# A change to a kernel

A Trainium2 kernel in raw Bass. Each change is traced through the code before it is run; then its result is given, and at the end why.

## The inputs

From the reference program:

~~~python
kernel_name = 'mk_adj_preln_d2_adj_r2_d075bb'
_drawn_inputs = setup_inputs
def setup_inputs(seed: int=0):
    np.random.seed(seed)
    _w = jnp.asarray
    def _rec_inputs():
        import jax
        import jax.numpy as jnp
        _gk = jax.random.key(seed)
        x = -0.0005207 + 1.001 * jax.random.normal(jax.random.fold_in(_gk, 1), (8192, 128), jnp.float32)
        _a = jax.random.bernoulli(jax.random.fold_in(_gk, 2), 0.000244141, (8192, 8192))
        _a = jnp.logical_or(_a, jnp.swapaxes(_a, -1, -2))
        _a = jnp.logical_or(_a, jnp.eye(8192, dtype=bool))
        adj = _a.astype(jnp.int32)
        return (x, adj)
    x, adj = _rec_inputs()
    def _L0_gnn_setup():
        import jax, jax.numpy as jnp
        import numpy as np
        N = 4096
        D_IN = 128
        D_OUT = 128
        ALPHA = 0.2
        key = jax.random.key(seed)
        k_x, k_adj, k_w, k_a1, k_a2 = jax.random.split(key, 5)
        xx = jax.random.normal(k_x, (N, D_IN), dtype=jnp.float32)
        adj_hat = jax.random.randint(k_adj, (N, N), 0, 2, dtype=jnp.int32)
        weight = jax.random.normal(k_w, (D_IN, D_OUT), dtype=jnp.float32) * (1.0 / np.sqrt(D_IN))
        weight_a1 = jax.random.normal(k_a1, (D_OUT, 1), dtype=jnp.float32) * (1.0 / np.sqrt(D_OUT))
        weight_a2 = jax.random.normal(k_a2, (D_OUT, 1), dtype=jnp.float32) * (1.0 / np.sqrt(D_OUT))
        return {'xx': xx, 'adj_hat': adj_hat, 'weight': weight, 'weight_a1': weight_a1, 'weight_a2': weight_a2}
    _L0_gnn_all = _L0_gnn_setup()
    _L0_gnn_in = {k: v for k, v in _L0_gnn_all.items() if k in ('weight', 'weight_a1', 'weight_a2')}
    del _L0_gnn_all
    def _L1_gnn_setup():
        import jax, jax.numpy as jnp
        import numpy as np
        N = 3072
        IN_DIM = 128
        OUT_DIM = 128
        NUM_HEADS = 4
        HEAD_DIM = OUT_DIM // NUM_HEADS
        NEG_SLOPE = 0.2
        key = jax.random.key(seed)
        k_x, k_adj, k_W, k_a = jax.random.split(key, 4)
        x = jax.random.normal(k_x, (N, IN_DIM), dtype=jnp.float32)
        adj = jax.random.randint(k_adj, (N, N), 0, 2, dtype=jnp.int32)
        W = jax.random.normal(k_W, (IN_DIM, OUT_DIM), dtype=jnp.float32) / np.sqrt(IN_DIM)
        a = jax.random.normal(k_a, (2 * HEAD_DIM,), dtype=jnp.float32) / np.sqrt(2 * HEAD_DIM)
        return {'x': x, 'adj': adj, 'W': W, 'a': a}
    _L1_gnn_all = _L1_gnn_setup()
    _L1_gnn_in = {k: v for k, v in _L1_gnn_all.items() if k in ('W', 'a')}
    del _L1_gnn_all
    return {'x': x, 'adj': adj, 'L0_gnn_weight': _L0_gnn_in['weight'], 'L0_gnn_weight_a1': _L0_gnn_in['weight_a1'], 'L0_gnn_weight_a2': _L0_gnn_in['weight_a2'], 'L1_gnn_W': _L1_gnn_in['W'], 'L1_gnn_a': _L1_gnn_in['a']}
def setup_inputs(seed=0):
    import zlib
    import numpy as np
    out = dict(_drawn_inputs(seed))
    spreads = {}
    factors = {}
    for name, (base, spread) in spreads.items():
        noise = np.random.default_rng([zlib.crc32(name.encode()), seed]).standard_normal(out[name].shape)
        drawn = base * np.exp(spread * noise) if base else spread * noise
        out[name] = jnp.asarray(drawn.astype(out[name].dtype))
    for name, factor in factors.items():
        out[name] = (out[name] * factor).astype(out[name].dtype)
    return out
~~~

## The kernel

This version passes the check below. Parts that the changes do not touch are left out, as marked.

~~~python
from contextlib import ExitStack
import concourse.bass as bass
from concourse import mybir
P = 128
D = 128
HEADS = (1, 4)
MAXH = max(HEADS)
F_DST = D
F_SRC = D + MAXH
GROW = D + MAXH
WIDTH = D + 2 * MAXH
FOUND = 8
CHUNKS = 8
RING = 4
QUARTERS = 4
PER_Q = CHUNKS // QUARTERS
SLOTS = 16
ALWAYS = 7
LAG = 4
SLOPE = 0.2
EPS = 1e-5
BIG = 1e30
MASKED = -1e30
ALU = mybir.AluOpType
ACT = mybir.ActivationFunctionType
# ... lines 26 to 28 left out
AX = mybir.AxisListType.X
class Count:
    def __init__(self):
        self.base = 0
        self.n = 0
    def inc(self):
        self.n += 1
        return self.base + self.n
    def now(self):
        return self.base + self.n
def build(nc, x, adj, w0, w0_a1, w0_a2, w1, a1h, out):
    N = x.shape[0]
    NT = N // P
    NG = NT // 2
    CH = N // CHUNKS
    QC = N // QUARTERS
    HD = D // HEADS[1]
    assert x.shape[1] == D and NG % 2 == 0 and NG >= LAG + 4 and LAG % 2 == 0
    tables = [nc.dram_tensor(f"table{layer}", [N, GROW], F32).ap() for layer in range(2)]
    x_pt = x.rearrange("(t p) d -> p t d", p=P)
    out_pt = out.rearrange("(t p) d -> p t d", p=P)
    table_pt = [t.rearrange("(t p) d -> p t d", p=P) for t in tables]
    adj_tq = adj.rearrange("(g s p) (q k c) -> g s q p k c", s=2, p=P, q=QUARTERS, k=PER_Q)
    with ExitStack() as ctx:
        def sb(name, shape, dt=F32):
            return ctx.enter_context(nc.sbuf_tensor(name, shape, dt))
        def bank(name):
            return ctx.enter_context(nc.psum_tensor(name, [P, 512], F32))
        def sem(name):
            return ctx.enter_context(nc.semaphore(name))
        ring = sb("ring", [P, RING, PER_Q, CH + FOUND], I32)
        x_sb = sb("x_sb", [P, NT, D])
        tab = sb("tab", [P, NT, WIDTH])
        gath = sb("gath", [P, 2, 2, SLOTS, GROW])
# ... lines 63 to 66 left out
        ident = sb("ident", [P, P])
        ones_i = sb("ones_i", [P, FOUND], I32)
        ones_f = sb("ones_f", [P, P])
        eps_col = sb("eps_col", [P, 1])
# ... lines 71 to 75 left out
        h_sb = sb("h_sb", [P, 2, D])
        ht_sb = sb("ht_sb", [P, 2, D])
# ... lines 78 to 92 left out
        own = sb("own", [P, 2, D])
        stats = sb("stats", [P, 2, 6])
        stats_all = sb("stats_all", [P, NT, 6])
        mean_var = sb("mean_var", [P, 2, 2])
        var_all = sb("var_all", [P, NT])
        diff_all = sb("diff_all", [P, NT])
        std = sb("std", [P, NT])
        rstd = sb("rstd", [P, NT])
        shift = sb("shift", [P, NT])
# ... lines 102 to 105 left out
        ps_t = bank("ps_t")
        ps_h = bank("ps_h")
        ps_n = bank("ps_n")
        ps_sum = [bank(f"ps_sum{b}") for b in range(2)]
# ... lines 110 to 112 left out
        x_loaded = sem("x_loaded")
# ... lines 114 to 125 left out
        vec_done = sem("vec_done")
        dve_passed = sem("dve_passed")
        var_ready = sem("var_ready")
        std_ready = sem("std_ready")
        ln_ready = sem("ln_ready")
# ... lines 131 to 134 left out
        tab_ready = sem("tab_ready")
        table_stored = sem("table_stored")
# ... lines 137 to 150 left out
        flag_ready = sem("flag_ready")
        out_stored = sem("out_stored")
        PARTS = ((0, 4), (4, 8), (8, 12), (12, 16), (16, 17))
        WPARTS = len(PARTS)
        def both(g):
            return bass.ds(2 * g, 2)
        def own_f(column, heads, g):
            return tab[:, both(g), column:column + heads]
        block = ctx.enter_context(nc.Block())
        @block.sync
        def _(sp):
            sp.dma_start(w_ext[:, 0, 0:D], w0).then_inc(weights_loaded, 16)
            sp.dma_start(w_ext[:, 1, 0:D], w1).then_inc(weights_loaded, 16)
            sp.dma_start(x_sb[:, :, :], x_pt).then_inc(x_loaded, 16)
            def load_pair(g, first):
                for j in range(2 * QUARTERS):
                    slot = j % RING
                    if not (first and j < RING):
                        sp.wait_ge(adj_scanned, 2 * QUARTERS * g + j - RING + 1)
                    sp.dma_start(ring[:, slot, :, 0:CH],
                                 adj_tq[g, j // QUARTERS, j % QUARTERS]).then_inc(adj_landed[slot], 16)
            load_pair(0, True)
            with sp.Fori(1, NG) as g:
                load_pair(g, False)
            sp.wait_ge(flag_ready, 1)
            dense = sp.value_load(dense_flag[0:1, 0:1])
            with sp.If(dense > 0):
                pass
            with sp.Else():
                with sp.Fori(0, NG) as g:
                    sp.wait_ge(x1_ready, NG + g + 1)
                    sp.dma_start(out_pt[:, both(g), :], x_sb[:, both(g), :]).then_inc(out_stored, 16)
            sp.wait_ge(out_stored, 16 * NG)
        @block.gpsimd
        def _(pool):
            nc.gpsimd.memset(a_cols[:, :, :], 0.0).then_inc(a_cleared, 1)
            nc.gpsimd.memset(ident[:, :], 0.0).then_inc(ident_ready, 1)
            pool.wait_ge(ident_ready, 1)
            nc.gpsimd.affine_select(out=ident[:, :], in_=ident[:, :], compare_op=ALU.not_equal, fill=1.0, base=0,
                                    pattern=[[-1, P]], channel_multiplier=1).then_inc(consts_ready, 1)
            nc.gpsimd.iota(chunk_base[:, :, :, :], [[0, 2], [-CH, CHUNKS], [0, FOUND]], base=N,
                           channel_multiplier=0, allow_small_or_imprecise_dtypes=True).then_inc(consts_ready, 1)
            nc.gpsimd.iota(self_key[:, :], [[-P, NT]], base=N, channel_multiplier=-1,
                           allow_small_or_imprecise_dtypes=True).then_inc(consts_ready, 1)
            landed = [pool.alloc_register(f"landed{b}") for b in range(2)]
            for b in range(2):
                pool.reg_mov(landed[b], 0)
            def pair_landed(b):
                pool.wait_ge(slot_landed[b], pool.snap(landed[b]))
                pool.sem_inc(rows_gathered, 1)
            def gather_pair(layer, g, b, buffer_used, previous):
                u = layer * NG + g
                pool.wait_ge(idx_ready, u + 1)
                if buffer_used:
                    pool.wait_ge(sums_ready, u - 1)
                if layer == 0:
                    pool.wait_ge(slots_counted, g + 1)
                pool.wait_ge(table_stored, 16 * NG * (layer + 1))
                slots = [pool.value_load(n_slots[0:1, bass.ds(2 * g + s, 1)]) for s in range(2)]
                for s in range(2):
                    for k in range(SLOTS):
                        if s == 0 and k == 2 and previous:
                            pair_landed(1 - b)
                        def gather():
                            nc.gpsimd.indirect_dma_start(
                                gath[:, b, s, k, :], None, tables[layer],
                                bass.IndirectOffsetOnAxis(ap=idx_buf[b][:, s * SLOTS + k:s * SLOTS + k + 1], axis=0),
                                bounds_check=N - 1, oob_is_err=False).then_inc(slot_landed[b], 16)
                            pool.reg_add(landed[b], landed[b], 16)
                        if k < ALWAYS:
                            gather()
                        else:
                            with pool.If(slots[s] > k):
                                gather()
            def gather_layer(layer):
                gather_pair(layer, 0, 0, layer > 0, False)
                gather_pair(layer, 1, 1, layer > 0, True)
                with pool.Fori(1, NG // 2) as d:
                    for b in range(2):
                        gather_pair(layer, 2 * d + b, b, True, True)
                pair_landed(1)
            gather_layer(0)
            pool.wait_ge(flag_ready, 1)
            dense = pool.value_load(dense_flag[0:1, 0:1])
            with pool.If(dense > 0):
                pass
            with pool.Else():
                gather_layer(1)
        @block.scalar
        def _(act):
            act.wait_ge(a_cleared, 1)
            act.dma_start(a_cols[:, 0, 0:1], w0_a2).then_inc(a_loaded, 16)
            act.dma_start(a_cols[:, 0, MAXH:MAXH + 1], w0_a1).then_inc(a_loaded, 16)
            for h in range(HEADS[1]):
                rows = slice(h * HD, (h + 1) * HD)
                act.dma_start(a_cols[rows, 1, h:h + 1], a1h[HD:2 * HD, :]).then_inc(a_loaded, 16)
                act.dma_start(a_cols[rows, 1, MAXH + h:MAXH + h + 1], a1h[0:HD, :]).then_inc(a_loaded, 16)
            act.wait_ge(wt_in_psum, 1)
            nc.scalar.activation(w_t[:, :, :], pt2, ACT.Copy).then_inc(wt_copied, 1)
            act.wait_ge(wa_in_psum, 1)
            nc.scalar.activation(w_ext[:, :, D:WIDTH], ph2[:, :, 0:2 * MAXH], ACT.Copy).then_inc(w_ext_ready, 1)
            act.wait_ge(var_ready, 1)
            act.wait_ge(dve_consts, 1)
            nc.scalar.activation(std[:, :], var_all[:, :], ACT.Sqrt, bias=eps_col[:, 0:1]).then_inc(std_ready, 1)
            def relu_pair(layer, g, peeled):
                u = layer * NG + g
                act.wait_ge(ln_ready, 1 if layer == 0 else g + 2)
                if not peeled:
                    act.wait_ge(ht_in_psum, u)
                for s in range(2):
                    t = bass.ds(2 * g + s, 1)
                    done = nc.scalar.activation(h_sb[:, s, :], x_sb[:, t, :], ACT.Relu, bias=shift[:, t],
                                                scale=rstd[:, t])
                done.then_inc(h_ready, 1)
            def copy_ht(layer, g, peeled):
                u = layer * NG + g
                act.wait_ge(ht_in_psum, u + 1)
                if not peeled:
                    act.wait_ge(hw_in_psum, u)
                nc.scalar.activation(ht_sb[:, :, :], pt2, ACT.Copy).then_inc(ht_copied, 1)
            def copy_table(layer, g):
                u = layer * NG + g
                act.wait_ge(hw_in_psum, u + 1)
                nc.scalar.activation(tab[:, both(g), :], ph2, ACT.Copy).then_inc(tab_ready, 1)
            def store_table(layer, g):
                act.wait_ge(tab_ready, layer * NG + g + 1)
                act.dma_start(table_pt[layer][:, both(g), :], tab[:, both(g), 0:GROW]).then_inc(table_stored, 16)
            relu_pair(0, 0, True)
            copy_ht(0, 0, True)
            relu_pair(0, 1, False)
            copy_table(0, 0)
            with act.Fori(1, NG - 1) as g:
                copy_ht(0, g, False)
                relu_pair(0, g + 1, False)
                store_table(0, g - 1)
                copy_table(0, g)
            copy_ht(0, NG - 1, False)
            store_table(0, NG - 2)
            copy_table(0, NG - 1)
            store_table(0, NG - 1)
            def exps(layer, a):
                heads = HEADS[layer]
                act.wait_ge(scores_ready, layer * NG + a + 1)
                nc.scalar.activation(score[:, :, 0:heads, :], score[:, :, 0:heads, :], ACT.Exp).then_inc(exps_ready, 1)
            def weigh(a, b):
                act.wait_ge(probs_ready, a + 1)
                for s in range(2):
                    for first, end in PARTS:
                        for k in range(first, end):
                            rows = gath[:, b, s, k, 0:D] if k < SLOTS else None
                            if k < SLOTS:
                                done = nc.scalar.activation(rows, rows, ACT.Copy, scale=prob[:, s, 0, k:k + 1])
                            else:
                                done = nc.scalar.activation(own[:, s, :], tab[:, bass.ds(2 * a + s, 1), 0:D], ACT.Copy,
                                                            scale=prob[:, s, 0, k:k + 1])
                        done.then_inc(weighted, 1)
            def stream_step(a, b, steady):
                if steady or a >= 2:
                    relu_pair(1, a - 2, False)
                    copy_ht(1, a - 2, False)
                    copy_table(1, a - 2)
                if steady or a < NG:
                    exps(0, a)
                    if steady or a >= 1:
                        act.wait_ge(sums_ready, a)
                    weigh(a, b)
                if steady or a >= 2:
                    store_table(1, a - 2)
                if steady or 1 <= a <= NG:
                    act.wait_ge(var_ready, a + 1)
                    nc.scalar.activation(std[:, 0:2], mean_var[:, :, 1], ACT.Sqrt, bias=eps_col[:, 0:1])\
                        .then_inc(std_ready, 1)
            for a in range(2):
                stream_step(a, a % 2, False)
            with act.Fori(1, NG // 2) as d:
                for b in range(2):
                    stream_step(2 * d + b, b, True)
            for a in range(NG, NG + 2):
                stream_step(a, a % 2, False)
            act.wait_ge(flag_ready, 1)
            dense = act.value_load(dense_flag[0:1, 0:1])
            with act.If(dense > 0):
                pass
            with act.Else():
                with act.Fori(0, NG) as a:
                    exps(1, a)
        @block.tensor
        def _(pe):
            pe.wait_ge(consts_ready, 3)
            pe.wait_ge(weights_loaded, 32)
            for layer in range(2):
                done = nc.tensor.transpose(pt2[:, layer, :], w_ext[:, layer, 0:D], ident[:, :])
            done.then_inc(wt_in_psum, 1)
            pe.wait_ge(wt_copied, 1)
            pe.wait_ge(a_loaded, 16 * (2 + 2 * HEADS[1]))
            for layer in range(2):
                done = nc.tensor.matmul(ph2[:, layer, 0:2 * MAXH], w_t[:, layer, :], a_cols[:, layer, :],
                                        start=True, stop=True)
            done.then_inc(wa_in_psum, 1)
            pe.wait_ge(w_ext_ready, 1)
            pe.wait_ge(dve_consts, 1)
            def turn(layer, g, peeled):
                u = layer * NG + g
                pe.wait_ge(h_ready, u + 1)
                if not peeled:
                    pe.wait_ge(ht_copied, u)
                for s in range(2):
                    done = nc.tensor.transpose(pt2[:, s, :], h_sb[:, s, :], ident[:, :])
                done.then_inc(ht_in_psum, 1)
            def project(layer, g, peeled):
                u = layer * NG + g
                pe.wait_ge(ht_copied, u + 1)
                if not peeled:
                    pe.wait_ge(tab_ready, u)
                for s in range(2):
                    done = nc.tensor.matmul(ph2[:, s, :], ht_sb[:, s, :], w_ext[:, layer, :], start=True, stop=True)
                done.then_inc(hw_in_psum, 1)
            def sum_rows(layer, a, b, buffer_used):
                u = layer * NG + a
                if buffer_used:
                    pe.wait_ge(x1_ready, u - 1)
                for s in range(2):
                    for part, (first, end) in enumerate(PARTS):
                        pe.wait_ge(weighted, WPARTS * (2 * u + s) + part + 1)
                        for k in range(first, end):
                            rows = gath[:, b, s, k, 0:D] if k < SLOTS else own[:, s, :]
                            done = nc.tensor.matmul(sum2[b][:, s, :], ident[:, :], rows, start=(k == 0),
                                                    stop=(k == SLOTS))
                done.then_inc(sums_ready, 1)
            def count_used(g):
                pe.wait_ge(keys_ready, g + 1)
                nc.tensor.matmul(ps_n[0:1, 0:2 * SLOTS], ones_f[:, 0:1], keys[:, :, :], start=True, stop=True)\
                    .then_inc(used_in_psum, 1)
            turn(0, 0, True)
            project(0, 0, True)
            with pe.Fori(1, NG) as g:
                turn(0, g, False)
                project(0, g, False)
            def stream_step(g, b, steady):
                if steady or g - LAG >= 2:
                    turn(1, g - LAG - 2, False)
                    project(1, g - LAG - 2, False)
                if steady or 0 <= g - LAG < NG:
                    sum_rows(0, g - LAG, b, steady or g - LAG >= 2)
                if steady or 1 <= g <= NG:
                    count_used(g - 1)
            for g in range(LAG + 2):
                stream_step(g, g % 2, False)
# ... lines 399 to 401 left out
            for g in range(NG, NG + LAG + 2):
                stream_step(g, g % 2, False)
            pe.wait_ge(flag_in, 1)
            nc.tensor.matmul(ps_n[0:1, 64:65], ones_f[:, 0:1], any_flag[:, :], start=True, stop=True)\
                .then_inc(flag_summed, 1)
            pe.wait_ge(flag_ready, 1)
            dense = pe.value_load(dense_flag[0:1, 0:1])
            with pe.If(dense > 0):
                pass
            with pe.Else():
                with pe.Fori(0, NG // 2) as d:
                    for b in range(2):
                        sum_rows(1, 2 * d + b, b, True)
        @block.vector
        def _(dve):
            steps = Count()
            nc.vector.memset(ring[:, :, :, CH:CH + FOUND], 1)
            nc.vector.memset(ones_i[:, :], 1)
            nc.vector.memset(ones_f[:, :], 1.0)
            nc.vector.memset(last_found[:, :, :], float(N))
            nc.vector.memset(gath[:, :, :, :, :], 0.0)
            nc.vector.memset(eps_col[:, :], EPS).then_inc(dve_consts, 1)
            dve.wait_ge(dve_consts, 1)
            dve.wait_ge(x_loaded, 16)
            with dve.Fori(0, NT) as t:
                nc.vector.bn_stats(stats_all[:, bass.ds(t, 1), :], x_sb[:, bass.ds(t, 1), :]).then_inc(vec_done, 1)
            steps.n = NT
            dve.wait_ge(vec_done, steps.now())
            me, mo, ve, vo = (stats_all[:, :, i] for i in (1, 4, 2, 5))
            nc.vector.tensor_tensor(shift[:, :], me, mo, ALU.add)
            nc.vector.tensor_tensor(diff_all[:, :], me, mo, ALU.subtract).then_inc(vec_done, 1)
            nc.vector.tensor_tensor(var_all[:, :], ve, vo, ALU.add)
            dve.wait_ge(vec_done, steps.inc())
            nc.vector.scalar_tensor_tensor(diff_all[:, :], diff_all[:, :], 0.25, diff_all[:, :], ALU.mult, ALU.mult)\
                .then_inc(vec_done, 1)
            dve.wait_ge(vec_done, steps.inc())
            nc.vector.scalar_tensor_tensor(var_all[:, :], var_all[:, :], 1.0 / D, diff_all[:, :], ALU.mult, ALU.add)\
                .then_inc(var_ready, 1)
            dve.wait_ge(std_ready, 1)
            nc.vector.reciprocal(rstd[:, :], std[:, :]).then_inc(vec_done, 1)
            dve.wait_ge(vec_done, steps.inc())
            nc.vector.scalar_tensor_tensor(shift[:, :], shift[:, :], -0.5, rstd[:, :], ALU.mult, ALU.mult)\
                .then_inc(ln_ready, 1)
            dve.wait_ge(ln_ready, 1)
            def scan(g, b, j):
                quarter, c = divmod(j, PER_Q)
                slot, s = quarter % RING, quarter // QUARTERS
                if c == 0:
                    dve.wait_ge(adj_landed[slot], 16 * (2 * QUARTERS // RING * g + quarter // RING + 1))
                    dve.sem_inc(dve_passed, 1)
                ins = nc.vector.max_index(found[:, b, s, j % CHUNKS, :], ones_i[:, :], ring[:, slot, c, :])
                if c == PER_Q - 1:
                    ins.then_inc(adj_scanned, 1)
            def add_parts(layer, a, b):
                heads = HEADS[layer]
                dve.wait_ge(rows_gathered, layer * NG + a + 1)
                f_src = own_f(F_SRC, heads, a)
                f_dst = gath[:, b, :, :, F_DST:F_DST + heads].rearrange("p s k h -> p s h k")
                nc.vector.tensor_tensor(score[:, :, 0:heads, 0:SLOTS], f_dst,
                                        f_src.unsqueeze(3).to_broadcast([P, 2, heads, SLOTS]), ALU.add)
                nc.vector.tensor_tensor(score[:, :, 0:heads, SLOTS], own_f(F_DST, heads, a), f_src, ALU.add)\
                    .then_inc(vec_done, 1)
                return steps.inc()
            def leaky(layer, after):
                e = score[:, :, 0:HEADS[layer], :]
                dve.wait_ge(vec_done, after)
                nc.vector.scalar_tensor_tensor(e, e, SLOPE, e, ALU.mult, ALU.max).then_inc(vec_done, 1)
                return steps.inc()
            def mask(layer, a, after):
                heads = HEADS[layer]
                e = score[:, :, 0:heads, :]
                dve.wait_ge(vec_done, after)
                nc.vector.tensor_tensor(e, e, pen[:, both(a), :].unsqueeze(2).to_broadcast([P, 2, heads, SLOTS + 1]),
                                        ALU.add).then_inc(vec_done, 1)
                return steps.inc()
            def row_max(layer, after):
                heads = HEADS[layer]
                dve.wait_ge(vec_done, after)
                nc.vector.tensor_reduce(top[:, :, 0:heads], score[:, :, 0:heads, :], AX, ALU.max).then_inc(vec_done, 1)
                return steps.inc()
            def minus_max(layer, after):
                heads = HEADS[layer]
                e = score[:, :, 0:heads, :]
                dve.wait_ge(vec_done, after)
                nc.vector.tensor_tensor(e, e, top[:, :, 0:heads].unsqueeze(3).to_broadcast([P, 2, heads, SLOTS + 1]),
                                        ALU.subtract).then_inc(scores_ready, 1)
            def row_total(layer, a):
                heads = HEADS[layer]
                dve.wait_ge(exps_ready, layer * NG + a + 1)
                nc.vector.tensor_reduce(total[:, :, 0:heads], score[:, :, 0:heads, :], AX, ALU.add)\
                    .then_inc(vec_done, 1)
                return steps.inc()
            def invert(layer, after):
                heads = HEADS[layer]
                dve.wait_ge(vec_done, after)
                nc.vector.reciprocal(inv[:, :, 0:heads], total[:, :, 0:heads]).then_inc(vec_done, 1)
                return steps.inc()
            def normalise(layer, a, after, buffer_used):
                heads = HEADS[layer]
                dve.wait_ge(vec_done, after)
                if buffer_used:
                    dve.wait_ge(weighted, 2 * WPARTS * (layer * NG + a))
                nc.vector.tensor_tensor(prob[:, :, 0:heads, :], score[:, :, 0:heads, :],
                                        inv[:, :, 0:heads].unsqueeze(3).to_broadcast([P, 2, heads, SLOTS + 1]),
                                        ALU.mult).then_inc(probs_ready, 1)
            def residual(layer, c, b):
                u = layer * NG + c
                dve.wait_ge(sums_ready, u + 1)
                rows = x_sb[:, both(c), :]
                nc.vector.tensor_tensor(rows, sum2[b], rows, ALU.add).then_inc(x1_ready, 1)
            def give_indices(layer, g, b):
                nc.vector.tensor_copy(idx_buf[b][:, :].rearrange("p (s k) -> p s k", s=2),
                                      idx_all[:, both(g), :]).then_inc(idx_ready, 1)
            def stream_step(g, b, steady):
                def has(pair):
                    return steady or 0 <= pair < NG
# ... lines 518 to 651 left out
                if listing:
# ... lines 653 to 656 left out
                    nc.vector.tensor_scalar(pen[:, both(g - 1), 0:SLOTS], keys[:, :, :], 0.0, MASKED, ALU.is_equal,
                                            ALU.mult).then_inc(vec_done, 1)
                    steps.inc()
                if scanning:
                    scan(g, b, 12)
                if listing:
                    dve.wait_ge(vec_done, after_flag)
                    nc.vector.tensor_scalar(pen[:, both(g - 1), SLOTS], self_flag[:, both(g - 1)], 0.0, MASKED,
                                            ALU.is_equal, ALU.mult).then_inc(vec_done, 1)
                    steps.inc()
                if scanning:
                    scan(g, b, 13)
                if listing:
                    nc.vector.tensor_reduce(keys_sum[:, both(g - 1)], keys[:, :, :], AX, ALU.add).then_inc(vec_done, 1)
                    steps.inc()
                if has(a + 2):
# ... lines 673 to 679 left out
            with dve.Fori((LAG + 2) // 2, NG // 2) as d:
                STEPS = 21
# ... lines 682 to 687 left out
            for g in range(NG, NG + LAG + 2):
                stream_step(g, g % 2, False)
            dve.wait_ge(vec_done, steps.now())
            nc.vector.tensor_reduce(row_flag[:, 0:1], last_found[:, :, :].rearrange("p s c -> p (s c)"), AX, ALU.min)
            nc.vector.tensor_tensor(flags[:, 0, :], cand_sum[:, :], keys_sum[:, :], ALU.not_equal)
            nc.vector.tensor_tensor(flags[:, 1, :], pen[:, :, 0], pen[:, :, SLOTS], ALU.add).then_inc(vec_done, 1)
            dve.wait_ge(vec_done, steps.inc())
            nc.vector.tensor_scalar(row_flag[:, 2:3], row_flag[:, 0:1], float(CH), None, ALU.is_lt)
            nc.vector.tensor_reduce(row_flag[:, 1:2], flags[:, 0, :], AX, ALU.max)
            nc.vector.tensor_scalar(flags[:, 2, :], flags[:, 1, :], 1.5 * MASKED, None, ALU.is_lt)\
                .then_inc(vec_done, 1)
            dve.wait_ge(vec_done, steps.inc())
            nc.vector.tensor_reduce(row_flag[:, 3:4], flags[:, 2, :], AX, ALU.max).then_inc(vec_done, 1)
            dve.wait_ge(vec_done, steps.inc())
            nc.vector.tensor_reduce(any_flag[:, :], row_flag[:, 1:4], AX, ALU.max).then_inc(flag_in, 1)
            dve.wait_ge(flag_summed, 1)
            nc.vector.tensor_copy(dense_flag[0:1, 0:1], ps_n[0:1, 64:65]).then_inc(flag_ready, 1)
            dve.wait_ge(flag_ready, 1)
            def list_step(a, b, first, last):
                after = add_parts(1, a, b)
                if not last:
# ... lines 709 to 730 left out
                            rows = tab[:, bass.ds(2 * a + s, 1), 0:D].rearrange("p o (h d) -> p (o h) d", h=HEADS[1])
                            w = prob[:, s, :, SLOTS]
                            nc.vector.tensor_tensor(own[:, s, :].rearrange("p (h d) -> p h d", h=HEADS[1]), rows,
                                                    w.unsqueeze(2).to_broadcast([P, HEADS[1], HD]), ALU.mult)\
                                .then_inc(weighted, 1)
            dense = dve.value_load(dense_flag[0:1, 0:1])
            with dve.If(dense > 0):
                pass
            with dve.Else():
                give_indices(1, 0, 0)
                give_indices(1, 1, 1)
                L1_STEPS = 6
                before = steps.n
                list_step(0, 0, True, False)
                list_step(1, 1, False, False)
                assert steps.n == before + 2 * L1_STEPS, steps.n - before
# ... lines 747 to 756 left out
def kernel(x, adj, L0_gnn_weight, L0_gnn_weight_a1, L0_gnn_weight_a2, L1_gnn_W, L1_gnn_a):
# ... lines 758 to 767 left out
    args = [nc.dram_tensor(n, a.shape, mybir.dt.from_np(a.dtype), kind="ExternalInput").ap()
            for n, a in arrays.items()]
    out = nc.dram_tensor("out", arrays["x"].shape, F32, kind="ExternalOutput").ap()
# ... lines 771 to 774 left out
~~~

## The check

Each version is built for the chip and then run in the instruction-level simulator with its race detector on. The run must end, and the outputs must be finite and agree with the reference within bounds. A version can fail by a data race, a semaphore race, a deadlock, NaN or inf, wrong values, a read of memory that it has not written, or a refusal by the build. The simulator fills memory that was never written with NaN and refuses most reads of bytes that still belong to an earlier tile.

## Change 1, to the kernel above

~~~diff
--- before.py
+++ after.py
@@ -156,6 +156,29 @@
             return bass.ds(2 * g, 2)
         def own_f(column, heads, g):
             return tab[:, both(g), column:column + heads]
+        PASSES = [(layer, slice(h * (D // heads), (h + 1) * (D // heads)))
+                  for layer, heads in enumerate(HEADS) for h in range(heads)]
+        DENSE_STEPS = 8
+        d_adj_int = ring[:, :, :, :].rearrange("p a b c -> p (a b c)")[:, 0:N]
+        d_pen = d_adj_int.bitcast(F32)
+        d_score = gath[:, :, :, :, :].rearrange("p a b c d -> p (a b c d)")[:, 0:N]
+        d_f_dst = x_sb[:, :, :].rearrange("p t d -> p (t d)")
+        adj_t = adj.rearrange("(t p) c -> t p c", p=P)
+        d_top = sb("d_top", [P, 1])
+        d_total = sb("d_total", [P, 1])
+        d_adj_landed = sem("d_adj_landed")
+        d_rest_landed = sem("d_rest_landed")
+        d_diag_ready = sem("d_diag_ready")
+        d_spread = sem("d_spread")
+        d_scores_ready = sem("d_scores_ready")
+        d_exps_ready = sem("d_exps_ready")
+        d_probs_ready = sem("d_probs_ready")
+        d_block_ready = sem("d_block_ready")
+        d_turned = sem("d_turned")
+        d_turned_copied = sem("d_turned_copied")
+        d_sum_ready = sem("d_sum_ready")
+        d_out_ready = sem("d_out_ready")
+        pe_passed = sem("pe_passed")
         block = ctx.enter_context(nc.Block())
         @block.sync
         def _(sp):
@@ -175,12 +198,27 @@
             sp.wait_ge(flag_ready, 1)
             dense = sp.value_load(dense_flag[0:1, 0:1])
             with sp.If(dense > 0):
-                pass
+                for layer in range(2):
+                    source = (x_pt, out_pt)[layer]
+                    sp.dma_start(x_sb[:, :, :], source).then_inc(x_loaded, 16)
+                    for n, (_, cols) in enumerate(PASSES):
+                        if PASSES[n][0] != layer:
+                            continue
+                        with sp.Fori(0, NT) as t:
+                            tile = n * NT + t
+                            sp.wait_ge(d_out_ready, tile)
+                            sp.dma_start(d_adj_int, adj_t[t]).then_inc(d_adj_landed, 16)
+                            sp.dma_start(own[:, 1, 0:cols.stop - cols.start], source[:, bass.ds(t, 1), cols])\
+                                .then_inc(d_rest_landed, 16)
+                            sp.wait_ge(d_out_ready, tile + 1)
+                            sp.dma_start(out_pt[:, bass.ds(t, 1), cols], own[:, 0, 0:cols.stop - cols.start])\
+                                .then_inc(out_stored, 16)
+                            sp.wait_ge(out_stored, 16 * (tile + 1))
             with sp.Else():
                 with sp.Fori(0, NG) as g:
                     sp.wait_ge(x1_ready, NG + g + 1)
                     sp.dma_start(out_pt[:, both(g), :], x_sb[:, both(g), :]).then_inc(out_stored, 16)
-            sp.wait_ge(out_stored, 16 * NG)
+                sp.wait_ge(out_stored, 16 * NG)
         @block.gpsimd
         def _(pool):
             nc.gpsimd.memset(a_cols[:, :, :], 0.0).then_inc(a_cleared, 1)
@@ -233,7 +271,7 @@
             pool.wait_ge(flag_ready, 1)
             dense = pool.value_load(dense_flag[0:1, 0:1])
             with pool.If(dense > 0):
-                pass
+                pool.wait_ge(flag_ready, 1)
             with pool.Else():
                 gather_layer(1)
         @block.scalar
@@ -252,9 +290,8 @@
             act.wait_ge(var_ready, 1)
             act.wait_ge(dve_consts, 1)
             nc.scalar.activation(std[:, :], var_all[:, :], ACT.Sqrt, bias=eps_col[:, 0:1]).then_inc(std_ready, 1)
-            def relu_pair(layer, g, peeled):
-                u = layer * NG + g
-                act.wait_ge(ln_ready, 1 if layer == 0 else g + 2)
+            def relu_pair(u, g, normed, peeled=False):
+                act.wait_ge(ln_ready, normed)
                 if not peeled:
                     act.wait_ge(ht_in_psum, u)
                 for s in range(2):
@@ -262,31 +299,29 @@
                     done = nc.scalar.activation(h_sb[:, s, :], x_sb[:, t, :], ACT.Relu, bias=shift[:, t],
                                                 scale=rstd[:, t])
                 done.then_inc(h_ready, 1)
-            def copy_ht(layer, g, peeled):
-                u = layer * NG + g
+            def copy_ht(u, peeled=False):
                 act.wait_ge(ht_in_psum, u + 1)
                 if not peeled:
                     act.wait_ge(hw_in_psum, u)
                 nc.scalar.activation(ht_sb[:, :, :], pt2, ACT.Copy).then_inc(ht_copied, 1)
-            def copy_table(layer, g):
-                u = layer * NG + g
+            def copy_table(u, g):
                 act.wait_ge(hw_in_psum, u + 1)
                 nc.scalar.activation(tab[:, both(g), :], ph2, ACT.Copy).then_inc(tab_ready, 1)
             def store_table(layer, g):
                 act.wait_ge(tab_ready, layer * NG + g + 1)
                 act.dma_start(table_pt[layer][:, both(g), :], tab[:, both(g), 0:GROW]).then_inc(table_stored, 16)
-            relu_pair(0, 0, True)
-            copy_ht(0, 0, True)
-            relu_pair(0, 1, False)
+            relu_pair(0, 0, 1, True)
+            copy_ht(0, True)
+            relu_pair(1, 1, 1)
             copy_table(0, 0)
             with act.Fori(1, NG - 1) as g:
-                copy_ht(0, g, False)
-                relu_pair(0, g + 1, False)
+                copy_ht(g)
+                relu_pair(g + 1, g + 1, 1)
                 store_table(0, g - 1)
-                copy_table(0, g)
-            copy_ht(0, NG - 1, False)
+                copy_table(g, g)
+            copy_ht(NG - 1)
             store_table(0, NG - 2)
-            copy_table(0, NG - 1)
+            copy_table(NG - 1, NG - 1)
             store_table(0, NG - 1)
             def exps(layer, a):
                 heads = HEADS[layer]
@@ -306,9 +341,9 @@
                         done.then_inc(weighted, 1)
             def stream_step(a, b, steady):
                 if steady or a >= 2:
-                    relu_pair(1, a - 2, False)
-                    copy_ht(1, a - 2, False)
-                    copy_table(1, a - 2)
+                    relu_pair(NG + a - 2, a - 2, a)
+                    copy_ht(NG + a - 2)
+                    copy_table(NG + a - 2, a - 2)
                 if steady or a < NG:
                     exps(0, a)
                     if steady or a >= 1:
@@ -330,7 +365,23 @@
             act.wait_ge(flag_ready, 1)
             dense = act.value_load(dense_flag[0:1, 0:1])
             with act.If(dense > 0):
-                pass
+                for layer in range(2):
+                    act.wait_ge(var_ready, 1 + NG + layer + 1)
+                    nc.scalar.activation(std[:, :], var_all[:, :], ACT.Sqrt, bias=eps_col[:, 0:1])\
+                        .then_inc(std_ready, 1)
+                    with act.Fori(0, NG) as g:
+                        u = (2 + layer) * NG + g
+                        relu_pair(u, g, 1 + NG + layer + 1)
+                        copy_ht(u)
+                        copy_table(u, g)
+                    for n in range(len(PASSES)):
+                        if PASSES[n][0] != layer:
+                            continue
+                        with act.Fori(0, NT) as t:
+                            tile = n * NT + t
+                            act.wait_ge(d_scores_ready, tile + 1)
+                            nc.scalar.activation(d_score, d_score, ACT.Exp, bias=d_top[:, 0:1])\
+                                .then_inc(d_exps_ready, 1)
             with act.Else():
                 with act.Fori(0, NG) as a:
                     exps(1, a)
@@ -349,16 +400,14 @@
             done.then_inc(wa_in_psum, 1)
             pe.wait_ge(w_ext_ready, 1)
             pe.wait_ge(dve_consts, 1)
-            def turn(layer, g, peeled):
-                u = layer * NG + g
+            def turn(u, peeled=False):
                 pe.wait_ge(h_ready, u + 1)
                 if not peeled:
                     pe.wait_ge(ht_copied, u)
                 for s in range(2):
                     done = nc.tensor.transpose(pt2[:, s, :], h_sb[:, s, :], ident[:, :])
                 done.then_inc(ht_in_psum, 1)
-            def project(layer, g, peeled):
-                u = layer * NG + g
+            def project(layer, u, peeled=False):
                 pe.wait_ge(ht_copied, u + 1)
                 if not peeled:
                     pe.wait_ge(tab_ready, u)
@@ -381,15 +430,15 @@
                 pe.wait_ge(keys_ready, g + 1)
                 nc.tensor.matmul(ps_n[0:1, 0:2 * SLOTS], ones_f[:, 0:1], keys[:, :, :], start=True, stop=True)\
                     .then_inc(used_in_psum, 1)
-            turn(0, 0, True)
+            turn(0, True)
             project(0, 0, True)
             with pe.Fori(1, NG) as g:
-                turn(0, g, False)
-                project(0, g, False)
+                turn(g)
+                project(0, g)
             def stream_step(g, b, steady):
                 if steady or g - LAG >= 2:
-                    turn(1, g - LAG - 2, False)
-                    project(1, g - LAG - 2, False)
+                    turn(NG + g - LAG - 2)
+                    project(1, NG + g - LAG - 2)
                 if steady or 0 <= g - LAG < NG:
                     sum_rows(0, g - LAG, b, steady or g - LAG >= 2)
                 if steady or 1 <= g <= NG:
@@ -407,7 +456,33 @@
             pe.wait_ge(flag_ready, 1)
             dense = pe.value_load(dense_flag[0:1, 0:1])
             with pe.If(dense > 0):
-                pass
+                for layer in range(2):
+                    with pe.Fori(0, NG) as g:
+                        u = (2 + layer) * NG + g
+                        turn(u)
+                        project(layer, u)
+                    for n, (_, cols) in enumerate(PASSES):
+                        if PASSES[n][0] != layer:
+                            continue
+                        with pe.Fori(0, NT) as t:
+                            pe.wait_ge(d_diag_ready, n * NT + t + 1)
+                            nc.tensor.matmul(ps_h[:, 0:P], ones_f[:, :], h_sb[:, 0, :], start=True, stop=True)\
+                                .then_inc(d_spread, 1)
+                        with pe.Fori(0, NT) as t:
+                            tile = n * NT + t
+                            def block(j, first, last):
+                                pe.wait_ge(d_block_ready, tile * NT + j + 1)
+                                pe.sem_inc(pe_passed, 1)
+                                nc.tensor.transpose(ps_t[:, 0:P], h_sb[:, 1, :], ident[:, :])\
+                                    .then_inc(d_turned, 1)
+                                pe.wait_ge(d_turned_copied, tile * NT + j + 1)
+                                pe.sem_inc(pe_passed, 1)
+                                return nc.tensor.matmul(ps_sum[0][:, 0:cols.stop - cols.start], ht_sb[:, 0, :],
+                                                        tab[:, bass.ds(j, 1), cols], start=first, stop=last)
+                            block(0, True, False)
+                            with pe.Fori(1, NT - 1) as j:
+                                block(j, False, False)
+                            block(NT - 1, False, True).then_inc(d_sum_ready, 1)
             with pe.Else():
                 with pe.Fori(0, NG // 2) as d:
                     for b in range(2):
@@ -422,27 +497,29 @@
             nc.vector.memset(gath[:, :, :, :, :], 0.0)
             nc.vector.memset(eps_col[:, :], EPS).then_inc(dve_consts, 1)
             dve.wait_ge(dve_consts, 1)
-            dve.wait_ge(x_loaded, 16)
-            with dve.Fori(0, NT) as t:
-                nc.vector.bn_stats(stats_all[:, bass.ds(t, 1), :], x_sb[:, bass.ds(t, 1), :]).then_inc(vec_done, 1)
-            steps.n = NT
-            dve.wait_ge(vec_done, steps.now())
-            me, mo, ve, vo = (stats_all[:, :, i] for i in (1, 4, 2, 5))
-            nc.vector.tensor_tensor(shift[:, :], me, mo, ALU.add)
-            nc.vector.tensor_tensor(diff_all[:, :], me, mo, ALU.subtract).then_inc(vec_done, 1)
-            nc.vector.tensor_tensor(var_all[:, :], ve, vo, ALU.add)
-            dve.wait_ge(vec_done, steps.inc())
-            nc.vector.scalar_tensor_tensor(diff_all[:, :], diff_all[:, :], 0.25, diff_all[:, :], ALU.mult, ALU.mult)\
-                .then_inc(vec_done, 1)
-            dve.wait_ge(vec_done, steps.inc())
-            nc.vector.scalar_tensor_tensor(var_all[:, :], var_all[:, :], 1.0 / D, diff_all[:, :], ALU.mult, ALU.add)\
-                .then_inc(var_ready, 1)
-            dve.wait_ge(std_ready, 1)
-            nc.vector.reciprocal(rstd[:, :], std[:, :]).then_inc(vec_done, 1)
-            dve.wait_ge(vec_done, steps.inc())
-            nc.vector.scalar_tensor_tensor(shift[:, :], shift[:, :], -0.5, rstd[:, :], ALU.mult, ALU.mult)\
-                .then_inc(ln_ready, 1)
-            dve.wait_ge(ln_ready, 1)
+            def norm_all(times, loads):
+                dve.wait_ge(x_loaded, 16 * loads)
+                with dve.Fori(0, NT) as t:
+                    nc.vector.bn_stats(stats_all[:, bass.ds(t, 1), :], x_sb[:, bass.ds(t, 1), :]).then_inc(vec_done, 1)
+                steps.n += NT
+                dve.wait_ge(vec_done, steps.now())
+                me, mo, ve, vo = (stats_all[:, :, i] for i in (1, 4, 2, 5))
+                nc.vector.tensor_tensor(shift[:, :], me, mo, ALU.add)
+                nc.vector.tensor_tensor(diff_all[:, :], me, mo, ALU.subtract).then_inc(vec_done, 1)
+                nc.vector.tensor_tensor(var_all[:, :], ve, vo, ALU.add)
+                dve.wait_ge(vec_done, steps.inc())
+                nc.vector.scalar_tensor_tensor(diff_all[:, :], diff_all[:, :], 0.25, diff_all[:, :], ALU.mult,
+                                               ALU.mult).then_inc(vec_done, 1)
+                dve.wait_ge(vec_done, steps.inc())
+                nc.vector.scalar_tensor_tensor(var_all[:, :], var_all[:, :], 1.0 / D, diff_all[:, :], ALU.mult,
+                                               ALU.add).then_inc(var_ready, 1)
+                dve.wait_ge(std_ready, times)
+                nc.vector.reciprocal(rstd[:, :], std[:, :]).then_inc(vec_done, 1)
+                dve.wait_ge(vec_done, steps.inc())
+                nc.vector.scalar_tensor_tensor(shift[:, :], shift[:, :], -0.5, rstd[:, :], ALU.mult, ALU.mult)\
+                    .then_inc(ln_ready, 1)
+                dve.wait_ge(ln_ready, times)
+            norm_all(1, 1)
             def scan(g, b, j):
                 quarter, c = divmod(j, PER_Q)
                 slot, s = quarter % RING, quarter // QUARTERS
@@ -735,7 +812,69 @@
                                 .then_inc(weighted, 1)
             dense = dve.value_load(dense_flag[0:1, 0:1])
             with dve.If(dense > 0):
-                pass
+                for layer in range(2):
+                    norm_all(1 + NG + layer + 1, 2 + layer)
+                    dve.wait_ge(tab_ready, (3 + layer) * NG)
+                    for n, (_, cols) in enumerate(PASSES):
+                        if PASSES[n][0] != layer:
+                            continue
+                        head = cols.start // (D // HEADS[layer])
+                        width = cols.stop - cols.start
+                        with dve.Fori(0, NT) as t:
+                            k = n * NT + t
+                            nc.vector.tensor_scalar(h_sb[:, 0, :], ident[:, :],
+                                                    tab[:, bass.ds(t, 1), F_DST + head:F_DST + head + 1]
+                                                    .rearrange("p o c -> p (o c)"), None, ALU.mult)\
+                                .then_inc(d_diag_ready, 1)
+                            dve.wait_ge(d_spread, k + 1)
+                            nc.vector.tensor_scalar(d_f_dst[:, bass.ds(P * t, P)], ps_h[:, 0:P], 0.0, None, ALU.add)\
+                                .then_inc(vec_done, 1)
+                        steps.n += NT
+                        dve.wait_ge(vec_done, steps.now())
+                        before = steps.n
+                        with dve.Fori(0, NT) as t:
+                            tile = n * NT + t
+                            steps.base, steps.n = before + t * DENSE_STEPS, 0
+                            f_src = tab[:, bass.ds(t, 1), F_SRC + head:F_SRC + head + 1].rearrange("p o c -> p (o c)")
+                            dve.wait_ge(d_adj_landed, 16 * (tile + 1))
+                            nc.vector.tensor_scalar(d_pen, d_adj_int, 0.0, None, ALU.is_gt).then_inc(vec_done, 1)
+                            dve.wait_ge(vec_done, steps.inc())
+                            nc.vector.tensor_scalar(d_pen, d_pen, 1.0, BIG, ALU.subtract, ALU.mult)\
+                                .then_inc(vec_done, 1)
+                            steps.inc()
+                            nc.vector.tensor_scalar(d_score, d_f_dst, f_src, None, ALU.add).then_inc(vec_done, 1)
+                            dve.wait_ge(vec_done, steps.inc())
+                            nc.vector.scalar_tensor_tensor(d_score, d_score, SLOPE, d_score, ALU.mult, ALU.max)\
+                                .then_inc(vec_done, 1)
+                            dve.wait_ge(vec_done, steps.inc())
+                            nc.vector.tensor_tensor(d_score, d_score, d_pen, ALU.add).then_inc(vec_done, 1)
+                            dve.wait_ge(vec_done, steps.inc())
+                            nc.vector.tensor_reduce(d_top[:, :], d_score, AX, ALU.max).then_inc(vec_done, 1)
+                            dve.wait_ge(vec_done, steps.inc())
+                            nc.vector.tensor_scalar(d_top[:, :], d_top[:, :], -1.0, None, ALU.mult)\
+                                .then_inc(d_scores_ready, 1)
+                            dve.wait_ge(d_exps_ready, tile + 1)
+                            nc.vector.scalar_tensor_tensor(d_score, d_pen, 0.0, d_score, ALU.is_equal, ALU.mult)\
+                                .then_inc(d_probs_ready, 1)
+                            dve.wait_ge(d_probs_ready, tile + 1)
+                            nc.vector.tensor_reduce(d_total[:, :], d_score, AX, ALU.add).then_inc(vec_done, 1)
+                            dve.wait_ge(vec_done, steps.inc())
+                            nc.vector.reciprocal(d_total[:, :], d_total[:, :]).then_inc(vec_done, 1)
+                            after_inv = steps.inc()
+                            assert steps.n == DENSE_STEPS, steps.n
+                            with dve.Fori(0, NT) as j:
+                                nc.vector.tensor_copy(h_sb[:, 1, :], d_score[:, bass.ds(P * j, P)])\
+                                    .then_inc(d_block_ready, 1)
+                                dve.wait_ge(d_turned, tile * NT + j + 1)
+                                nc.vector.tensor_copy(ht_sb[:, 0, :], ps_t[:, 0:P]).then_inc(d_turned_copied, 1)
+                            dve.wait_ge(d_sum_ready, tile + 1)
+                            dve.wait_ge(d_rest_landed, 16 * (tile + 1))
+                            dve.wait_ge(vec_done, after_inv)
+                            dve.wait_ge(out_stored, 16 * tile)
+                            nc.vector.scalar_tensor_tensor(own[:, 0, 0:width], ps_sum[0][:, 0:width], d_total[:, 0:1],
+                                                           own[:, 1, 0:width], ALU.mult, ALU.add)\
+                                .then_inc(d_out_ready, 1)
+                        steps.base, steps.n = 0, before + NT * DENSE_STEPS
             with dve.Else():
                 give_indices(1, 0, 0)
                 give_indices(1, 1, 1)
~~~

### Trace

1. Hunks in order.
- Setup adds `PASSES` (five entries), `DENSE_STEPS = 8`, views of `ring`, `gath` and `x_sb`, `d_top` and `d_total` ([128,1] each) and 13 semaphores.
- sync: the `If` gets a tile loop over `x_sb`, `ring`, `own` and `out`; the final `out_stored` wait moves into `Else`.
- gpsimd: the `If` gets a repeated wait on `flag_ready`.
- scalar: `relu_pair`, `copy_ht` and `copy_table` take u directly; the `If` gets a norm and projection sweep and an exp sweep.
- tensor: `turn` and `project` take u directly; the `If` gets spread matmuls and block transposes with `ps_h`, `ps_t`, `ps_sum[0]`.
- vector: the opening norm becomes `norm_all(times, loads)`; the `If` gets the dense softmax, which uses `steps`.

2. Which branch do the inputs take? Adjacency is Bernoulli(0.000244141), symmetrised, plus the diagonal, with N = 8192. The mean number of neighbours is about 8192 x 0.000488 = 4. The 16 slots are exceeded by a Poisson(4) row with probability of a few in a million, so over 8192 rows by a few percent. `found` holds 8 per chunk of 1024 columns at a mean near 0.5, so overflow there is rarer still. How the flag is assembled is partly left out, but the printed closing lines reduce overflow conditions to `any_flag`. `dense` is therefore almost surely 0, and every engine runs its `Else`.

3. Views. `ring` per partition holds 4 x 2 x 1032 = 8256 elements, and 0:8192 fits. `gath` holds 2 x 2 x 16 x 132 = 8448, which also fits. `x_sb` is 64 x 128 = 8192. int32 and float32 have the same width, so the `bitcast(F32)` keeps the shape. Two new columns add 8 bytes per partition before any padding. The printed semaphores plus 13 stay under the 256 on the core, of which some are reserved, as far as the omitted declarations can hide only a few dozen.

4. sync. `x_sb` is reloaded only in the `If`. In `Else` the 32 stores each wait `x1_ready >= NG + g + 1`, and `out_stored >= 16 * 32 = 512` now follows inside the same branch. The dense branch ends each tile with `out_stored >= 16 * (tile + 1)`, so it needs no such tail. The moved wait loses nothing.

5. gpsimd. `flag_ready >= 1` has already been met before the `If`, so the added wait cannot hold.

6. scalar refactor. Old layer 0: `ln_ready >= 1`; new calls pass 1. Old layer 1 with g = a - 2: `ln_ready >= g + 2 = a`; the new call `relu_pair(NG + a - 2, a - 2, a)` passes a, and u = 32 + a - 2 as before. First trip: a = 2 gives u = 32, wait 2. Middle: a = 16 gives u = 46, wait 16. Last: a = 33 gives u = 63, wait 33. `copy_ht(g)` and `copy_table(g, g)` in layer 0 give u = g, the old value. `peeled` stays True only for u = 0.

7. tensor refactor. `turn(NG + g - LAG - 2)` with g = 6 gives u = 32, as before, and `project(1, ...)` still picks `w_ext[:, 1, :]`. The nested `def block` lies within the tensor function, so the outer `block` of the decorators is untouched, and the `@block.vector` that follows still resolves to the outer name.

8. `norm_all(1, 1)`: waits are `x_loaded >= 16`, then `vec_done >= 64` after `steps.n += NT` from 0, then 65, 66, `std_ready >= 1`, 67, `ln_ready >= 1`. The old text had `steps.n = NT` and the same three `inc` calls. The main stream starts from `steps.n = 67` in both versions.

9. Dense operands, for legality. `d_pen`, `d_score` and `d_f_dst` are flat [128, 8192] SBUF operands. `ps_h` and `ps_t` are read by the vector engine, one PSUM input at a time, and the final `scalar_tensor_tensor` has only `ps_sum[0]` as PSUM tensor input, within the Trainium skill's limit of one. Matmul outputs are at most 136 columns, inside a bank. The moving operand `tab[:, bass.ds(j, 1), cols]` has an extra unit dim against a 2-D output; `weigh` pairs a similar operand with `own[:, s, :]` in an activation, but for a matmul, and for the `own` DMA from `source[:, bass.ds(t, 1), cols]`, the printed lines do not settle the builder's view. This remains a minor uncertainty about the build.

10. `steps` across the two branches. `steps` is a Python object, changed while code is emitted, not when the chip takes a branch. Call its value just before `with dve.If(dense > 0):` S. On the sparse route `vec_done` really reaches S at that point: the last increment before was the one that `after`-waits count with `steps.inc()`.
Emission of the `If` body then does the following, with NT = 64:
- layer 0: `norm_all` adds 64 + 3 = 67; one pass adds 64 for the spread, then `steps.base, steps.n = 0, before + NT * DENSE_STEPS` adds 512. Subtotal 643.
- layer 1: 67 + 4 x (64 + 512) = 2371.
After the `If`, `steps.base = 0` and `steps.n = S + 3014`.

11. Is S put back before `Else`? The lines following are `with dve.Else():`, `give_indices(1, 0, 0)`, `give_indices(1, 1, 1)`, `L1_STEPS = 6`, `before = steps.n`, `list_step(0, 0, True, False)`. None of them assigns `steps.n` or `steps.base`. `Count` is printed whole and knows nothing of branches. The `assert steps.n == before + 2 * L1_STEPS` compares differences, so it holds with the shifted base and the build is not stopped by it. In the version before, the `If` held only `pass`, so S carried over unharmed.

12. Run `list_step(0, 0, ...)` on the sparse route. `add_parts` waits `rows_gathered >= NG + 1 = 33`, which gpsimd can supply: `give_indices` increments `idx_ready`, `gather_pair(1, 0, ...)` goes. The two additions run, and the second takes `vec_done` to S + 1. `add_parts` returns `steps.inc()` = S + 3015. `leaky(1, after)` has `dve.wait_ge(vec_done, after)`, so it would wait for S + 3015. The middle of `list_step` is left out, but `after = add_parts(1, a, b)` is printed, and each helper that consumes such a value begins with this wait.

13. Can anything else raise `vec_done`? The printed increments are all on the vector engine; it is an in-order queue held at that wait. The 3014 missing increments belong to the branch not taken. So the vector engine stops. Then `scores_ready` never reaches 33, `exps(1, 0)` on scalar waits, `weighted` stalls tensor's `sum_rows(1, ...)`, and sync waits on `x1_ready >= 33` for the first store. No engine can release the others.

14. Remaining dense places, briefly: those instructions are not executed when `dense` is 0, so races or values there cannot be met earlier. Were the dense branch taken, its own waits count S plus what it executes and the mismatch would not arise.

15. Weighing. The refactored common path closes with unchanged counts. The shifted `steps.n` is certain on every schedule of the sparse route, and the inputs lead there with probability near one. A build refusal over the unit dims of step 9 would come earlier but is only possible. The forecast is that the run stops in layer 1's first list step, waiting for increments of `vec_done` from the untaken branch: a deadlock.

Verdict before the run: it deadlocks (chance of passing: 4 in 100).

### Result

The version deadlocked.

~~~text
DeadlockException: Deadlock detected!
simulate(): machine quiescent with 28 timeline(s) still parked — deadlock:
  core 0 I-1645: parked on SemWait { wait: SyncWait { sync_type: semaphore, id: 138, ant_name: Some("sums_ready"), wait_mode: sem_ge_reg, wait_value: None, wait_reg: Some("Pool_tmp_1642") }, receive_overhead_ns: 8 }
  core 0 I-2727: parked on SemWait { wait: SyncWait { sync_type: semaphore, id: 134, ant_name: Some("scores_ready"), wait_mode: sem_ge_reg, wait_value: None, wait_reg: Some("Activation_tmp_2724") }, receive_overhead_ns: 8 }
  core 0 I-3657: parked on SemWait { wait: SyncWait { sync_type: semaphore, id: 137, ant_name: Some("weighted"), wait_mode: sem_ge_reg, wait_value: None, wait_reg: Some("PE_tmp_3654") }, receive_overhead_ns: 29 }
  core 0 I-5588: parked on SemWait { wait: SyncWait { sync_type: semaphore, id: 116, ant_name: Some("vec_done"), wait_mode: sem_ge_imm, wait_value: Some(3757), wait_reg: None }, receive_overhead_ns: 7 }
[cut]
~~~

## Trying a fix

Steps 10 to 13 found it: `vec_done` is parked on 3757, step 12's S + 3015, so S is 742. The waits on `scores_ready`, `weighted` and `sums_ready` follow; the list is cut. A repair must hand `Else` the count from before the `If`.

~~~diff
--- before.py
+++ after.py
@@ -812,4 +812,5 @@
                                 .then_inc(weighted, 1)
             dense = dve.value_load(dense_flag[0:1, 0:1])
+            at_branch = (steps.base, steps.n)
             with dve.If(dense > 0):
                 for layer in range(2):
@@ -877,4 +878,5 @@
                         steps.base, steps.n = 0, before + NT * DENSE_STEPS
             with dve.Else():
+                steps.base, steps.n = at_branch
                 give_indices(1, 0, 0)
                 give_indices(1, 1, 1)
~~~

With both fields of `steps` restored, the first `leaky(1, after)` waits for 743, which `add_parts` supplies, and later list steps count as before the change. No instruction or memory is added, and the dense branch keeps its own count. The left-out end of `Else` likely relies only on the restored state. A second fault on the sparse route could have been hidden, but the other engines' `Else` counts match the passing version, so passing is very likely. Chance of passing: 93 in 100.

The patched version passed the check.

The run confirms that `Else` ends once `steps` is restored; nothing was run on a chip. The patch cures the fault and gives up nothing. The forecast's remark on the end of `Else` guessed at left-out lines, and the pass agrees with it. The dense branch was not taken: there, in the printed lines, scalar's `copy_table` rewrites `tab` without waiting until layer 1's `store_table` DMAs have read it, so a wait for `table_stored` at `32 * NG` belongs first.

## Why change 1 failed

The rule comes from the code: a wait value may count only increments executed on its own path, while `steps` advances as each body is emitted. Before the change the vector `If` held only `pass`, so nothing shifted the count that `Else` took over. A chip would hang too: the Trainium skill's page on debugging hangs lists unsatisfiable semaphore waits as a cause.

The trace in hindsight. The trace's forecast was right. Steps 10 to 12 decided it: 643 + 2371 = 3014, and the wait at S + 3015, which the trace left symbolic.

Step 2's choice of the sparse branch rested on partly left-out flag code; the parked wait, whose value only `Else` asks for, bears it out. Its tail is somewhat high: Poisson(4) exceeds 16 about once in a million rows, so in about one percent of draws of 8192 rows, which leaves the choice as it was. Step 12 relied on the helpers for the unseen middle of `list_step`, and the wait value agrees. Step 9's doubt about a build refusal is settled, since the simulator ran the program. The dense branch's own ordering was not run, and step 14 took it up only briefly.

To carry over. When wait values come from a Python counter and the body of a runtime `If` advances it, check that the `Else` body is emitted from the count at the branch, and that waits after both bodies hold whichever one ran; an assertion on differences does not notice a shifted base.
